# A change to a kernel

A Trainium2 kernel in Tile. Each change is traced through the code before it is run; then its result is given, and at the end why.

## The inputs

The reference program's inputs, by name, type and shape:

~~~text
x: float32 [8, 100, 512]
ctx_1024: float32 [8, 722, 512]
L0_attn_Wi: float32 [512, 512]
L0_attn_bi: float32 [512]
L0_attn_Wg: float32 [512, 512]
L0_attn_bg: float32 [512]
L0_attn_Wo: float32 [512, 512]
L0_attn_bo: float32 [512]
L0_xattn_gamma_media: float32 [512]
L0_xattn_beta_media: float32 [512]
L0_xattn_gamma_lat: float32 [512]
L0_xattn_beta_lat: float32 [512]
L0_xattn_Wq: float32 [512, 1024]
L0_xattn_bq: float32 [1024]
L0_xattn_Wkv: float32 [512, 2048]
L0_xattn_bkv: float32 [2048]
L0_xattn_Wo: float32 [1024, 512]
L0_xattn_bo: float32 [512]
L0_ffn_Wr: float32 [512, 8]
L0_ffn_br: float32 [8]
L0_ffn_W1: float32 [8, 512, 2048]
L0_ffn_W2: float32 [8, 2048, 512]
~~~

## The kernel

This version passes the check below. Parts that the changes do not touch are left out, as marked.

~~~python
from contextlib import ExitStack, nullcontext
import concourse.bass as bass
import concourse.tile as tile
from concourse import mybir
from concourse.masks import make_identity
from concourse._compat import with_exitstack
F32 = mybir.dt.float32
FR = mybir.dt.float32r
F16 = mybir.dt.float16
I32 = mybir.dt.int32
U32 = mybir.dt.uint32
AF = mybir.ActivationFunctionType
# ... lines 13 to 16 left out
P = 128
B, TQ, D = 8, 100, 512
NT = B * TQ
KD = D // P
M = 722
S = M + TQ
# ... lines 23 to 28 left out
ROWS = H * TQ
NMORE = 6
HALF = 384, 416
NTT = 7
GROUPS = (0, (128, 128)), (256, (128, 128)), (512, (128, 128, 32))
MANUAL = {mybir.EngineType.PE, mybir.EngineType.DVE, mybir.EngineType.Activation}
class Rows:
    def __init__(me, kern, u, j):
        me.kern, me.nc = kern, kern.nc
        me.u, me.j, me.n = u, j, GROUPS[u % 3][1][j]
        me.c = slice(j * P, j * P + me.n)
    def products(me):
        u, j, n, q, xt = me.u, me.j, me.n, me.kern.qs[me.u], me.kern.xts[me.u // 3]
        sp = me.kern.big(f"s{u}_{j}")
        for i, (k0, k1) in enumerate(((0, 512), (512, S))):
# ... lines 44 to 53 left out
        me.s = sp.rearrange("p a c -> p (a c)")[:, :S]
        me.a = me.kern.ap.tile([P, 950], F32, tag="a", name=f"a{u}_{j}")
# ... lines 56 to 59 left out
    def fold_low(me):
        n = me.n
        me.nc.vector.tensor_tensor(me.a[:n, :S], me.s[:n], me.a[:n, :S], ALU.add)
        me.s = me.a[:, :S]
    def max(me):
        n = me.n
        me.mx = me.kern.small.tile([P, 1], F32, tag="mx", name="mx")[:n]
        me.sm = me.kern.small.tile([P, 1], F32, tag="sm", name="sm")[:n]
        me.nc.vector.tensor_reduce(me.mx, me.s[:n], AX.X, ALU.max)
        me.nc.vector.tensor_scalar(me.mx, me.mx, -SCALE, None, ALU.mult)
    def exp(me):
        me.nc.scalar.activation(me.a[:me.n, :S], me.s[:me.n], AF.Exp, bias=me.mx, scale=SCALE, accum_out=me.sm)
# ... lines 72 to 76 left out
    def turn(me):
        n = me.n
        me.t = {}
        for k0, k1 in ((0, 4), (4, 7)) if n == P else ((0, 7),):
            t = me.kern.tr(f"at{me.u}_{me.j}_{k0}")
            if n < P:
                t = t.rearrange("p k n -> p (k n)")[:, :NKT * n].rearrange("p (k n) -> p k n", n=n)
            for k in range(k0, k1):
                me.nc.tensor.transpose(t[:, k - k0, :n], me.a[:n, k * P:(k + 1) * P], me.kern.ident[:n, :n])
            me.t[k0] = t[:, :k1 - k0, :n]
    def high(me, k0, k1):
        me.nc.scalar.copy(me.at[0][:, k0:k1, me.c], me.t[k0])
    def low(me, k0, k1):
        me.nc.vector.tensor_tensor(me.at[1][:, k0:k1, me.c], me.t[k0], me.at[0][:, k0:k1, me.c].bitcast(F32), ALU.subtract)
    def put(me, k0, k1):
        me.high(k0, k1)
        me.low(k0, k1)
class Norm:
    def __init__(me, kern, x, n, twice=False):
        me.kern, me.nc, me.x, me.n, me.twice = kern, kern.nc, x, n, twice
    def stats(me):
        me.st = me.kern.small.tile([P, 6], F32, tag="st", name="st")[:me.n]
        me.nc.vector.bn_stats(me.st, me.x)
    def rstd(me):
        me.mv = me.kern.small.tile([P, 2], F32, tag="mv", name="mv")[:me.n]
        me.r = me.kern.small.tile([P, 1], F32, tag="r", name="r")[:me.n]
        me.nc.vector.bn_aggr(me.mv, me.st)
        if me.twice:
            me.nc.vector.tensor_scalar(me.r, me.mv[:, 1:2], 1.0 + EPS, EPS * EPS, ALU.mult, ALU.add)
        else:
            me.nc.vector.tensor_scalar(me.r, me.mv[:, 1:2], EPS, None, ALU.add)
        me.nc.gpsimd.tensor_tensor(me.r, me.r, me.kern.mhalf[:me.n, :1], ALU.pow)
    def plain(me):
        me.nc.vector.tensor_scalar(me.x, me.x, me.mv[:, 0:1], me.r, ALU.subtract, ALU.mult)
    def center(me, out, g):
        me.out = out
        me.nc.vector.scalar_tensor_tensor(out, me.x, me.mv[:, 0:1], g, ALU.subtract, ALU.mult)
    def scale(me, b):
        me.nc.vector.scalar_tensor_tensor(me.out, me.out, me.r, b, ALU.mult, ALU.add)
class Turn:
    def __init__(me, kern, hi, lo, src, parts, name, acc=False):
        me.kern, me.hi, me.lo, me.src, me.n, me.name, me.acc = kern, hi, lo, src, parts, name, acc
    def turn(me):
        t = me.kern.acc(me.name).rearrange("p (k n) -> p k n", n=P) if me.acc else me.kern.tr(me.name)
        for k in range(KD):
            me.kern.nc.tensor.transpose(t[:, k, :me.n], me.src[:, k * P:(k + 1) * P], me.kern.ident[:me.n, :me.n])
        me.t = t[:, :, :me.n]
    def high(me):
        me.kern.nc.scalar.copy(me.hi, me.t)
    def low(me):
        me.kern.nc.vector.tensor_tensor(me.lo, me.t, me.hi.bitcast(F32), ALU.subtract)
    def put(me):
        me.turn()
        me.high()
        me.low()
class Prep:
    def __init__(me, kern, kt):
        me.kern, me.kt, me.n = kern, kt, min(P, M - kt * P)
        me.norm = Norm(kern, kern.raws[0, kt][:me.n], me.n)
    def stats(me):
        me.norm.stats()
        me.norm.rstd()
        me.norm.center(me.norm.x, me.kern.gm[:me.n])
    def scale(me):
        me.norm.scale(me.kern.bm[:me.n])
    def put(me):
        me.kern.media_turn(0, me.kt).put()
class Kern:
    def __init__(self, ctx, tc, io):
        self.tc, self.nc, self.io = tc, tc.nc, io
        nc = tc.nc
        self.const = ctx.enter_context(tc.tile_pool(name="const", bufs=1))
        self.dram = ctx.enter_context(tc.tile_pool(name="scratch", bufs=1, space=DRAM))
        self.ps = ctx.enter_context(tc.tile_pool(name="ps", bufs=2, space=PSUM))
        self.small = ctx.enter_context(tc.tile_pool(name="small", bufs=4))
# ... lines 152 to 156 left out
    def pools(self, st):
        return lambda n, bufs, side="left": st.enter_context(
            self.tc.tile_pool(name=n, bufs=bufs, side=side, reuse_waits="tile"))
    def big(self, name):
        return self.ps.tile([P, 2, 512], F32, tag="big", name=name)
    def acc(self, name):
        return self.ps.tile([P, 512], F32, tag="acc", name=name)
    def tr(self, name):
        return self.ps.tile([P, 4, P], F32, tag="tr", name=name)
    def split(self, hi, lo, src):
        self.nc.scalar.copy(hi, src)
        self.nc.vector.tensor_tensor(lo, src, hi.bitcast(F32), ALU.subtract)
    def mm3(self, out, pairs, late=False):
# ... lines 170 to 173 left out
        for q, (i, j) in enumerate(todo):
            (ah, al), (bh, bl) = pairs[i]
            a, b = ((al, bh), (ah, bl), (ah, bh))[j]
            self.nc.tensor.matmul(out, a, b, start=(q == 0), stop=(q == 3 * n - 1))
    def rows_bcast(self, pool, src, n, parts, name):
        t = pool.tile([parts, n], F32, name=name)
        self.nc.sync.dma_start(t, src.rearrange("(o n) -> o n", o=1).to_broadcast([parts, n]))
        return t
    def rstd(self, out, var, n, parts):
        self.nc.vector.tensor_scalar(out, var, EPS, None, ALU.add)
        self.nc.gpsimd.tensor_tensor(out, out, self.mhalf[:parts, :n], ALU.pow)
    def stats(self, mv, src, parts):
        st = self.small.tile([P, 6], F32, tag="st", name="st")
        self.nc.vector.bn_stats(st[:parts], src)
        self.nc.vector.bn_aggr(mv, st[:parts])
    def weight_raw(self, raws, i, src, name):
        raw = raws[i % len(raws)].tile([P, 4, 512], F32, tag="wraw", name=name + "_raw")
        self.nc.sync.dma_start(raw, src)
        return raw
    def weight_pair(self, splits, i, name):
        return [splits[i % len(splits)].tile([P, 4, 512], FR, tag=t, name=f"{name}_{t[1:]}") for t in ("whi", "wlo")]
    def phase_ab(self, cst):
        nc, tc, io = self.nc, self.tc, self.io
        self.x1d = self.dram.tile([B, TQ, D], F32, name="x1d")
        self.lnd = self.dram.tile([2, B, TQ, D], F32, name="lnd")
        self.lntd = self.dram.tile([2, B, P, KD, TQ], F32, name="lntd")
        self.qpd = [self.dram.tile([P, KD, 4, ROWS], F32, name=f"qpd{i}") for i in range(2)]
        with ExitStack() as st:
            pool = self.pools(st)
            one, t2, wp = pool("ab1", 1), pool("abt", 3), pool("abw", 3)
            a2s, ast = st.enter_context(ExitStack()), st.enter_context(ExitStack())
            a2 = self.pools(a2s)("a2", 2, "right")
            wa = self.pools(ast)("wa", 1, "right")
            def col(src, n, name):
                t = one.tile([P, n], F32, name=name)
                nc.scalar.dma_start(t, src.rearrange("(t p) -> p t", p=P), allow_slow_non_contiguous=True)
# ... lines 210 to 219 stand in the diff
                    eng.tensor_tensor(me.lo[i], me.raw[i], me.hi[i].bitcast(F32), ALU.subtract)
            def piece(w, et, name):
                t = [wa.tile([P, KD, 256], FR, name=f"{name}_{i}") for i in range(2)]
                return Weight([t[0]], [t[1]], [io[w][:, et * 256:(et + 1) * 256].rearrange("(k p) e -> p k e", p=P)], name)
            def weight(src, name):
                hi = wp.tile([P, 4, 512], FR, tag="whi", name=name + "_hi")
                lo = wp.tile([P, 4, 512], FR, tag="wlo", name=name + "_lo")
                k = [slice(0, 2), slice(2, 4)]
                w = Weight([hi[:, i, :] for i in k], [lo[:, i, :] for i in k], [src[:, i, :] for i in k], name)
                w.all = hi, lo
                return w
            def split(w):
                for i in range(2):
                    w.high(i)
                    w.low(i)
            xnT = [one.tile([P, KD, NT], FR, tag=f"T{i}", name=f"xnT{i}") for i in range(2)]
            def load_x(p):
                x = a2.tile([TQ, 2, D], F32, tag="x", bufs=3, name=f"x{p}")
                nc.sync.dma_start(x, io["x"][2 * p:2 * p + 2].rearrange("b t d -> t b d"))
                return x
            xs = [load_x(0), load_x(1)]
            bg, bi = col(io["bg"], 4, "bg"), col(io["bi"], 4, "bi")
            wg, wi = [], []
# ... lines 243 to 261 stand in the diff
                def products(me):
                    e, et = slice(me.et % 2 * P, (me.et % 2 + 1) * P), me.et
                    me.pt = self.big(f"ug{me.hf}{et}")
                    for i, w in ((1, wg[et // 2]), (0, wi[et // 2])):
                        self.mm3(me.pt[:, i, :400], [((w.hi[0][:, k, e], w.lo[0][:, k, e]), (xnT[0][:, k, me.c], xnT[1][:, k, me.c])) for k in range(KD)], late=True)
                def scan(me):
                    pt, et = me.pt, me.et
                    g = a2.tile([P, 2, 400], F32, tag="g", name=f"g{me.hf}{et}")
                    g, u = g[:, 0, :], g[:, 1, :]
                    nc.scalar.activation(g, pt[:, 1, :400], AF.Sigmoid, bias=bg[:, et:et + 1])
                    nc.vector.tensor_scalar(u, g, -1.0, 1.0, ALU.mult, ALU.add)
                    nc.vector.scalar_tensor_tensor(u, pt[:, 0, :400], bi[:, et:et + 1], u, ALU.add, ALU.mult)
                    nc.vector.memset(g.rearrange("p (b t) -> p b t", t=TQ)[:, :, 0:1], 0.0)
                    me.h = a2.tile([P, 400], F32, tag="h", name=f"h{me.hf}{et}")
                    nc.vector.tensor_tensor_scan(me.h, g, u, 0.0, ALU.mult, ALU.add)
                def split(me):
                    t = hT[me.et // 2]
                    self.split(t[0][:, me.et % 2, me.c], t[1][:, me.et % 2, me.c], me.h)
            class Latents:
                def __init__(me, b):
                    me.b, me.c = b, slice(b * TQ, (b + 1) * TQ)
# ... lines 283 to 305 stand in the diff
                    me.t = Turn(self, lnT[0][:, :, me.c], lnT[1][:, :, me.c], me.y, TQ, f"lnp{me.b}")
                    me.t.put()
                def rows(me):
                    b = me.b
                    t = a2.tile([TQ, 2, D], FR, tag="x", bufs=3, name=f"ln_{b}")
                    t = [t[:, 0, :], t[:, 1, :]]
                    nc.scalar.copy(t[0], me.y)
                    nc.vector.tensor_tensor(t[1], me.y, t[0].bitcast(F32), ALU.subtract)
                    for i in range(2):
                        nc.sync.dma_start(self.lnd[i, b], t[i].bitcast(F32))
                        nc.sync.dma_start(self.lntd[i, b], lnT[i][:, :, me.c].bitcast(F32))
            hT = [[t2.tile([P, 2, NT], FR, tag=f"h{i}", name=f"hT{i}_{p}") for i in range(2)] for p in range(2)]
            lnT = []
            wqk = {}
            qTs = {}
            def qk_weights(hh):
                cw = slice(hh * 512, hh * 512 + 512)
                wqk[hh] = (weight(io["Wq"][:, cw].rearrange("(k p) e -> p k e", p=P), f"wq{hh}"),
                           weight(io["WkT"][cw, :].rearrange("(h p) d -> p h d", p=P), f"wk{hh}"))
            class Heads:
                def __init__(me, hp, hf):
                    me.hp, me.c = hp, slice(hf * 400, hf * 400 + 400)
                    me.name = f"q{hp}_{hf}"
                def products(me):
                    hp, c, w = me.hp, me.c, wqk[me.hp // 2][0].all
                    if hp not in qTs or c.start == 0:
                        qTs[hp] = [t2.tile([P, 2, NT], FR, tag=f"h{i}", name=f"qT{i}_{hp}") for i in range(2)]
                    me.pt = self.big(me.name)
                    for j in range(2):
                        e = slice((2 * hp + j) % 4 * P, ((2 * hp + j) % 4 + 1) * P)
                        self.mm3(me.pt[:, j, :400], [((w[0][:, k, e], w[1][:, k, e]), (lnT[0][:, k, c], lnT[1][:, k, c])) for k in range(KD)])
                def split(me):
                    q = qTs[me.hp]
                    for j in range(2):
                        h = 2 * me.hp + j
                        nc.scalar.activation(q[0][:, j, me.c], me.pt[:, j, :400], AF.Identity, bias=bq[:, h:h + 1])
                        nc.vector.scalar_tensor_tensor(q[1][:, j, me.c], me.pt[:, j, :400], bq[:, h:h + 1], q[0][:, j, me.c].bitcast(F32), ALU.add, ALU.subtract)
            def q_heads(hp, hf):
                q = Heads(hp, hf)
                q.products()
                q.split()
            def q_keys(hp, hf, between=()):
                c = slice(hf * 400, hf * 400 + 400)
                w, q = wqk[hp // 2][1].all, qTs[hp]
                for dt in range(KD):
                    d = slice(dt * P, (dt + 1) * P)
                    if dt % 2:
                        pt = [self.acc(f"qp{hp}{dt}{hf}{j}") for j in range(2)]
                    else:
                        pt = self.big(f"qp{hp}{dt}{hf}")
                        pt = [pt[:, j, :] for j in range(2)]
                    stg = sp.tile([P, 4, 2, TQ], F32, tag="s", name=f"stg{hp}{dt}{hf}")
                    for j in range(2):
                        h = (2 * hp + j) % 4
                        self.mm3(pt[j][:, :400], [((w[0][:, h, d], w[1][:, h, d]), (q[0][:, j, c], q[1][:, j, c]))])
                    for j in range(2):
                        eng = nc.scalar.copy if j else nc.vector.tensor_copy
                        eng(stg[:, :, j, :], pt[j][:, :400].rearrange("p (b q) -> p b q", q=TQ))
                    nc.sync.dma_start(self.qpd[hf][:, dt, :, hp * 200:(hp + 1) * 200], stg.rearrange("p b j q -> p b (j q)"))
                    for f in between[dt:dt + 1]:
                        f()
# ... lines 367 to 376 stand in the diff
                wg[0].high(0)
                wg[0].low(0, nc.gpsimd)
                for b in range(4):
# ... lines 380 to 404 stand in the diff
                for b in (4, 5):
# ... lines 406 to 411 stand in the diff
                    ins[b].plain()
                G[0, 1].split()
                for b in (6, 7):
# ... lines 415 to 504 stand in the diff
                q_heads(3, 0)
                q_keys(2, 0, [pre[2].stats, pre[2].scale, pre[3].stats, pre[3].scale])
                pre[2].put()
                pre[3].put()
                q_keys(3, 0, [pre[4].stats, pre[4].scale, pre[5].stats, pre[5].scale])
                q_heads(2, 1)
                pre[4].put()
                pre[5].put()
                q_heads(3, 1)
                raw = one.tile([P, KD, NT], F32, tag="T1", name="qraw0")
                self.load_queries(0, raw)
                self.load_queries(1)
                q_keys(1, 1)
                self.split_queries(0, one.tile([P, KD, NT], FR, tag="T0", name="q_0"), raw)
                r0, r1 = self.first_rows = [Rows(self, 0, j) for j in range(2)]
                r0.products()
                r0.max()
                r0.exp()
                r1.products()
                r0.divide()
                q_keys(2, 1, [r1.max, r1.exp, r1.divide])
                q_keys(3, 1)
    def media(self, cst):
# ... lines 528 to 530 left out
        self.gm = self.rows_bcast(gb, self.io["gm"], D, P, "gm")
        self.bm = self.rows_bcast(gb, self.io["bm"], D, P, "bm")
        self.raws, self.xts, self.qs, self.qraws = {}, {}, {}, {}
    def load_rows(self, b):
        for kt in range(6):
            n = min(P, M - kt * P)
            self.raws[b, kt] = self.rawp.tile([P, D], F32, tag="raw", name=f"raw{b}_{kt}")
            self.nc.sync.dma_start(self.raws[b, kt][:n], self.io["ctx"][b, kt * P:kt * P + n, :])
    def load_latents(self, b):
        self.xts[b] = [(self.xtb if b % 2 else self.xta).tile([P, KD, S], FR, tag=f"xt{i}", name=f"xt{i}_{b}") for i in range(2)]
        for i in range(2):
            self.nc.sync.dma_start(self.xts[b][i][:, :, M:].bitcast(F32), self.lntd[i, b])
    def load(self, b):
        self.load_latents(b)
        self.load_rows(b)
    def load_queries(self, u, raw=None):
        r0, rows = GROUPS[u % 3]
        n = sum(rows)
        if raw is None:
            raw = self.qraws[u] = (self.qrp if u % 2 else self.qp).tile([P, KD, 288], F32, tag="qraw", bufs=1, name=f"qraw{u}")
        self.nc.sync.dma_start(raw[:, :, :n], self.qpd[u // 12][:, :, u // 3 % 4, r0:r0 + n])
    def split_queries(self, u, t, raw):
        n = sum(GROUPS[u % 3][1])
        self.nc.scalar.copy(t[:, :, :n], raw[:, :, :n])
        self.nc.vector.tensor_tensor(t[:, :, 320:576], raw[:, :, :256], t[:, :, :256].bitcast(F32), ALU.subtract)
        if n > 256:
            self.nc.vector.tensor_tensor(t[:, :, 288:320], raw[:, :, 256:288], t[:, :, 256:288].bitcast(F32), ALU.subtract)
        self.qs[u] = t
    def media_turn(self, b, kt):
        n = min(P, M - kt * P)
        c = slice(kt * P, kt * P + n)
        return Turn(self, self.xts[b][0][:, :, c], self.xts[b][1][:, :, c], self.raws[b, kt][:n], n, f"xp{b}_{kt}")
    def phase_c(self, cst):
        nc, tc, io = self.nc, self.tc, self.io
        self.otd = [self.dram.tile([P, KD, H, n], F32, name=f"otd{i}") for i, n in enumerate(HALF)]
        with ExitStack() as st:
            pool = self.pools(st)
            self.xtb, self.qp, two, xnp, otp, one = pool("cxtb", 1), pool("cq", 2), pool("c2", 2), pool("cxn", 9), pool("cot", 2), pool("c1", 1)
            self.init_slots(one)
            raws, xts, xns = self.raws, self.xts, {}
            def keys(b, kt):
                if kt == 6:
                    n = S - 6 * P
                    t = xnp.tile([P, D], FR, tag="x6", bufs=2, name=f"x6_{b}")
# ... lines 575 to 579 left out
                t = [xnp.tile([P, D], FR, tag=f"xn{i}", name=f"xn{i}_{b}_{kt}") for i in range(2)]
# ... lines 581 to 591 left out
            def queries(u):
                if u not in self.qraws:
                    self.load_queries(u)
                self.split_queries(u, self.qp.tile([P, KD, 576], FR, tag="q", name=f"q_{u}"), self.qraws.pop(u))
            class Values:
# ... lines 597 to 600 left out
                def products(me, dt):
                    at, n = me.at, me.n
                    d = slice(dt * P, (dt + 1) * P)
                    o = me.o[dt] = self.acc(f"o{me.u}_{dt}")[:, :n]
                    for kt in range(6):
                        x = xns[me.b, kt]
                        nc.tensor.matmul(o, x[1][:, d], at[0][:, kt, :n], start=(kt == 0), stop=False)
                        nc.tensor.matmul(o, x[0][:, d], at[1][:, kt, :n], start=False, stop=False)
                        nc.tensor.matmul(o, x[0][:, d], at[0][:, kt, :n], start=False, stop=False)
                    x = xns[me.b, 6]
                    nc.tensor.matmul(o, x[:118, d], at[0][:118, 6, :n], start=False, stop=False)
                    nc.tensor.matmul(o, x[:54, d], at[1][:54, 6, :n], start=False, stop=True)
                def copy(me, dt):
                    (nc.scalar.copy if dt % 2 else nc.vector.tensor_copy)(me.ot[:, dt, :me.n], me.o[dt])
                    if dt == KD - 1 and me.u < 3 * B - 1:
                        me.store()
                def store(me):
                    r0, t0 = GROUPS[me.u % 3][0], me.b * TQ
                    cut = min(max(HALF[0] - t0, 0), TQ)
                    for half, a, z in ((0, 0, cut), (1, cut, TQ)):
                        off, runs = t0 - half * HALF[0], []
                        for h in range(H):
                            q0, q1 = max(a, r0 - h * TQ), min(z, r0 + me.n - h * TQ)
                            if q0 >= q1:
                                continue
                            if runs and runs[-1][2:] == (q0, q1) and r0 <= runs[-1][0] * TQ and (h + 1) * TQ <= r0 + me.n:
                                runs[-1] = (runs[-1][0], h + 1, q0, q1)
                            else:
                                runs.append((h, h + 1, q0, q1))
                        for h0, h1, q0, q1 in runs:
                            dst = self.otd[half][:, :, h0:h1, off + q0:off + q1]
                            if h1 - h0 == 1:
                                o = h0 * TQ - r0
                                nc.sync.dma_start(dst[:, :, 0, :], me.ot[:, :, o + q0:o + q1])
                            else:
                                o = h0 * TQ - r0
                                src = me.ot[:, :, o:o + (h1 - h0) * TQ].rearrange("p k (h q) -> p k h q", q=TQ)
                                for k in range(KD):
                                    nc.sync.dma_start(dst[:, k], src[:, k, :, q0:q1])
            class Norms:
                def __init__(me, u):
                    b = u // 3 + 1
                    me.tiles = [(raws[b, kt], min(P, M - kt * P)) for kt in range(u % 3 * 2, u % 3 * 2 + 2)] if b < B else []
                def stats(me):
                    if not me.tiles:
                        return
                    me.mv = self.small.tile([P, 2, 2], F32, tag="mv2", name="mv2")
                    me.r = self.small.tile([P, 2], F32, tag="r2", name="r2")
                    st = self.small.tile([P, 2, 6], F32, tag="st2", name="st2")
                    n = min(n for x, n in me.tiles)
                    for i, (x, n) in enumerate(me.tiles):
                        nc.vector.bn_stats(st[:n, i, :], x[:n])
                    for i, (x, n) in enumerate(me.tiles):
                        nc.vector.bn_aggr(me.mv[:n, i, :], st[:n, i, :])
                    if n == P:
                        self.rstd(me.r, me.mv[:, :, 1], 2, P)
                    else:
                        for i, (x, n) in enumerate(me.tiles):
                            self.rstd(me.r[:n, i:i + 1], me.mv[:n, i, 1:2], 1, n)
                def center(me):
                    for i, (x, n) in enumerate(me.tiles):
                        nc.vector.scalar_tensor_tensor(x[:n], x[:n], me.mv[:n, i, 0:1], self.gm[:n], ALU.subtract, ALU.mult)
                def scale(me):
                    for i, (x, n) in enumerate(me.tiles):
                        nc.vector.scalar_tensor_tensor(x[:n], x[:n], me.r[:n, i:i + 1], self.bm[:n], ALU.mult, ALU.add)
            def turn_media(u, i):
                b = u // 3 + 1
                if b < B:
                    self.media_turn(b, u % 3 * 2 + i).put()
            def unit(u, v, norm):
                b = u // 3
                if u % 3 == 0 and b + 1 < B:
                    self.load_latents(b + 1)
                if (u + 1) % 3 == 0 and b + 2 < B:
# ... lines 675 to 678 left out
                at = [two.tile([P, NKT, 288], FR, tag=f"at{i}", name=f"at{i}_{u}") for i in range(2)]
# ... lines 680 to 683 left out
                if not u:
                    queries(1)
                    r[0].turn()
# ... lines 687 to 695 left out
                if u > 1:
                    norm.scale()
                    norm = Norms(u + 1)
                r[0].products()
                r[0].max()
                if u == 1:
                    self.first_rows[1].turn()
# ... lines 703 to 708 left out
                r[1].products()
                if u == 1:
                    norm.stats()
                    norm.center()
# ... lines 713 to 717 left out
                if len(r) == 2:
                    v.products(0)
                    r[0].turn()
                    r[0].high(0, 4)
                    r[1].divide()
                    r[0].low(0, 4)
                    r[0].high(4, 7)
                    r[0].low(4, 7)
                else:
                    r[1].divide()
                    r[2].products()
                    r[2].fold_high()
                    v.products(0)
                    r[0].turn()
                    r[2].fold_low()
                    r[2].max()
                    r[0].high(0, 4)
                    r[0].high(4, 7)
                    r[2].exp()
                    r[0].low(0, 4)
                    r[0].low(4, 7)
                v.copy(0)
                if u == 1:
                    norm.scale()
                    norm = Norms(2)
                v.products(1)
                if len(r) == 3:
                    r[2].divide()
                if u > 1:
                    norm.stats()
                r[1].turn()
# ... lines 749 to 751 left out
                if u > 1:
                    norm.center()
                v.products(2)
                if u + 1 < 3 * B:
                    queries(u + 1)
                if u == 1:
                    norm.stats()
                    norm.center()
                if len(r) == 3:
                    r[2].turn()
                    r[2].put(0, 7)
                if u == 1:
                    v.products(3)
# ... lines 765 to 776 left out
            norm = Norms(0)
# ... lines 778 to 780 left out
            with tc.manual_schedule(engines=MANUAL):
                for u in range(3 * B):
                    at, norm = unit(u, v, norm)
# ... lines 784 to 788 left out
    def load_consts(self):
        nc, io, c = self.nc, self.io, self.const
# ... lines 791 to 795 left out
    def init_slots(self, one):
        nc = self.nc
        W, NO = D + 4, 6
# ... lines 799 to 810 left out
    def phase_de(self):
        nc, tc, io = self.nc, self.tc, self.io
        NO, W = 6, D + 4
        with ExitStack() as st:
# ... lines 815 to 820 left out
            one = pool("e1", 1)
# ... lines 822 to 825 left out
            xs = one.tile([P, NTT, W], F32, name="xs")
            slot = one.tile([P, NTT], U32, name="slot")
            self.oslot = one.tile([P, NTT], U32, name="oslot")
            self.own = one.tile([P, NTT], U32, name="own")
            wp = (raws, splits)
# ... lines 831 to 833 left out
    def dense(self, wp, xs, slot, eo, nov, more):
        nc, tc, io = self.nc, self.tc, self.io
        W, NO, V = D + 4, 6, nc.vector
        with ExitStack() as st:
# ... lines 838 to 840 left out
            def load(i):
                half, h = i // H, i % H
                n = HALF[half]
                raws[half, h] = []
                for j in range(2):
                    t = orp.tile([P, 2, HALF[1]], F32, tag="oraw", name=f"oraw{half}{h}{j}")[:, :, :n]
                    self.before = nc.sync.dma_start(t, self.otd[half][:, 2 * j:2 * j + 2, h, :]).ins
                    raws[half, h].append(t)
            def weight(i, src, name):
                raw = wp[0][i % 2].tile([P, 4, 512], F32, tag="wraw", name=name + "_raw")
                nc.sync.dma_start(raw, src)
                hi = wp[1][i].tile([P, 4, 512], FR, tag="whi", name=name + "_hi")
                lo = wp[1][i].tile([P, 4, 512], FR, tag="wlo", name=name + "_lo")
# ... lines 854 to 865 left out
            wo = []
# ... lines 867 to 893 left out
            ovs, ots, acc, ox, x1, xrT, ys, prs, lgs, e128 = ({} for _ in range(10))
            rows = lambda t: min(P, NT - t * P)
            def turn_in(half, h):
                n, src = HALF[half], raws.pop((half, h))
# ... lines 898 to 933 left out
            def add(t):
                n, (ps, x) = rows(t), ox[t]
                row = xs[:n, t, :]
                V.tensor_tensor(row[:, :D], x, ps[:n, 0, :], ALU.add)
                if t + 2 < NTT:
                    load_x1(t + 2)
                mv = small.tile([P, 2], F32, tag="mv", name="mv")[:n]
                self.stats(mv, row[:, :D], n)
                self.rstd(row[:, D + 3:], mv[:, 1:2], 1, n)
                V.scalar_tensor_tensor(row[:, D + 2:D + 3], mv[:, 0:1], -1.0, row[:, D + 3:], ALU.mult, ALU.mult)
            def turn(t):
                n = rows(t)
                ps = self.tr(f"xr{t}")
                for k in range(KD):
                    nc.tensor.transpose(ps[:, k, :n], xs[:n, t, k * P:(k + 1) * P], self.ident[:n, :n])
                xrT[t] = two.tile([P, KD, P], F32, tag="xrT", bufs=1, name=f"xrT{t}")
                nc.scalar.copy(xrT[t][:, :, :n], ps[:, :, :n])
# ... lines 951 to 1170 left out
    def experts(self, wp, xs, slot, eo, nov):
        nc, tc, io = self.nc, self.tc, self.io
        W = D + 4
        with ExitStack() as st:
# ... lines 1175 to 1178 left out
            def load(j, end):
                for n in range(self.nw, min(j + 8, end)):
                    i, c = n // 8, n % 8
                    if i >= NE and i not in expert_of:
                        expert_of[i] = nc.values_load(eo[0:1, i - NE:i - NE + 1], engines=sp, min_val=0, max_val=NE - 1)
                    w = io["W1" if c < 4 else "W2"]
                    w = w[i] if i < NE else w[bass.ds(expert_of[i], 1)].rearrange("o d f -> (o d) f")
                    w = w[:, c * 512:(c + 1) * 512] if c < 4 else w[(c - 4) * 512:(c - 3) * 512, :]
                    raws[n] = self.weight_raw(wp[0], n, w.rearrange("(k p) f -> p k f", p=P), f"w{n}")
                    self.nw = n + 1
            splits = dict(enumerate(self.first[1]))
            def split(j, end):
                for n in range(self.ns, min(j + 1, end)):
                    load(n, end)
                    hi, lo = splits[n] = self.weight_pair(wp[1], n, f"w{n}")
                    raw = raws.pop(n)
                    self.split(hi, lo, raw)
                    self.ns = n + 1
            rows = {}
# ... lines 1198 to 1214 left out
            def block(i, xT, nxt, last):
                hT, hs, out, end = {}, {}, None, 8 * (last + 1)
                def turn(c):
                    t = [two.tile([P, 4, P], FR, tag=f"hT{c}{j}", bufs=1, name=f"hT{j}_{i}_{c}") for j in range(2)]
                    Turn(self, t[0], t[1], hs[c], P, f"hx{i}_{c}").put()
                    hT[c] = t
# ... lines 1221 to 1241 left out
                for c in range(4):
# ... lines 1243 to 1252 left out
                    for k in range(4):
                        ah, al, bh, bl = hT[c][0][:, k, :], hT[c][1][:, k, :], w[0][:, k, :], w[1][:, k, :]
# ... lines 1255 to 1294 left out
def kernel(**inputs):
# ... lines 1296 to 1314 left out
    arrays, io = {}, {}
    for name, v in host.items():
        v = np.ascontiguousarray(v)
        arrays["in_" + name] = v
        io[name] = nc.dram_tensor("in_" + name, v.shape, mybir.dt.from_np(v.dtype), kind="ExternalInput").ap()
    io["out"] = nc.dram_tensor("out", (NT, D), F32, kind="ExternalOutput").ap()
# ... lines 1321 to 1324 left out
~~~

## The check

Each version is built for the chip and then run in the instruction-level simulator with its race detector on. The run must end, and the outputs must be finite and agree with the reference within bounds. A version can fail by a data race, a semaphore race, a deadlock, NaN or inf, wrong values, a read of memory that it has not written, or a refusal by the build. The simulator fills memory that was never written with NaN and refuses most reads of bytes that still belong to an earlier tile. Tile gives a tile its slot at its first write; tiles of one tag take their slots in the order in which the code first writes them, while other ready work may be reordered; a deadlock over slots is found when the kernel is built.

## Change 1, to the kernel above

~~~diff
--- before.py
+++ after.py
@@ -210,10 +210,10 @@
                 return t
             class Weight:
                 def __init__(me, hi, lo, parts, name):
-                    me.hi, me.lo, me.raw = hi, lo, []
-                    for i, src in enumerate(parts):
-                        me.raw.append(wp.tile([P] + list(src.shape[1:]), F32, tag="wraw", name=f"{name}_raw{i}"))
-                        nc.sync.dma_start(me.raw[i], src)
+                    me.hi, me.lo, me.src, me.name, me.raw = hi, lo, parts, name, {}
+                def load(me, i):
+                    me.raw[i] = wp.tile([P] + list(me.src[i].shape[1:]), F32, tag="wraw", name=f"{me.name}_raw{i}")
+                    nc.sync.dma_start(me.raw[i], me.src[i])
                 def high(me, i):
                     nc.scalar.copy(me.hi[i], me.raw[i])
                 def low(me, i, eng=nc.vector):
@@ -243,19 +243,21 @@
             for et in range(2):
                 wg.append(piece("WgT", et, f"wg{et}"))
                 wi.append(piece("WiT", et, f"wi{et}"))
-            xs += [load_x(2), load_x(3)]
-            ins = [Norm(self, xs[b // 2][:, b % 2, :], TQ) for b in range(B)]
-            turns = []
-            for b in range(B):
+            wg[0].load(0)
+            wi[0].load(0)
+            wg[1].load(0)
+            xs.append(load_x(2))
+            ins, turns = {}, {}
+            def prepare(b):
+                ins[b] = Norm(self, xs[b // 2][:, b % 2, :], TQ)
                 c = slice(b * TQ, (b + 1) * TQ)
-                turns.append(Turn(self, xnT[0][:, :, c], xnT[1][:, :, c], ins[b].x, TQ, f"xnp{b}", acc=b in (2, 3)))
+                turns[b] = Turn(self, xnT[0][:, :, c], xnT[1][:, :, c], ins[b].x, TQ, f"xnp{b}", acc=b in (2, 3))
             wo = weight(io["WoT"].rearrange("(k p) e -> p k e", p=P), "wo")
             bq = col(io["bq"], H, "bq")
-            bo = self.rows_bcast(one, io["bo"], D, TQ, "bo")
-            gl = self.rows_bcast(one, io["gl"], D, TQ, "gl")
-            bl = self.rows_bcast(one, io["bl"], D, TQ, "bl")
-            box = self.rows_bcast(one, io["box"], D, TQ, "box")
-            hT = [[t2.tile([P, 2, NT], FR, tag=f"h{i}", name=f"hT{i}_{p}") for i in range(2)] for p in range(2)]
+            bo, gl, bl, box = (one.tile([TQ, D], F32, name=n) for n in ("bo", "gl", "bl", "box"))
+            def consts():
+                for t, n in ((bo, "bo"), (gl, "gl"), (bl, "bl"), (box, "box")):
+                    nc.sync.dma_start(t, io[n].rearrange("(o n) -> o n", o=1).to_broadcast([TQ, D]))
             class Gate:
                 def __init__(me, hf, et):
                     me.hf, me.et, me.c = hf, et, slice(hf * 400, hf * 400 + 400)
@@ -283,23 +285,27 @@
                 def load(me):
                     me.x = a2.tile([TQ, D], F32, tag="xr", bufs=3, name=f"xr{me.b}")
                     nc.sync.dma_start(me.x, io["x"][me.b])
+                def bias(me):
                     nc.gpsimd.tensor_tensor(me.x, me.x, bo, ALU.add)
                 def products(me):
                     c, w = me.c, wo.all
                     me.o = self.acc(f"o{me.b}")
                     self.mm3(me.o[:TQ], [((hT[k // 2][0][:, k % 2, c], hT[k // 2][1][:, k % 2, c]), (w[0][:, k, :], w[1][:, k, :])) for k in range(KD)])
-                def norm(me):
-                    b = me.b
+                def add(me):
                     nc.vector.tensor_tensor(me.x, me.x, me.o[:TQ], ALU.add)
-                    n = Norm(self, me.x, TQ, twice=True)
-                    n.stats()
-                    n.rstd()
-                    me.y = a2.tile([TQ, D], F32, tag="y", bufs=3, name=f"lat{b}")
-                    n.center(me.y, gl)
-                    n.scale(bl)
-                    z = a2.tile([TQ, D], F32, tag="z", bufs=1, name=f"x1_{b}")
+                    me.norm = Norm(self, me.x, TQ, twice=True)
+                def stats(me):
+                    me.norm.stats()
+                def rstd(me):
+                    me.norm.rstd()
+                def center(me):
+                    me.y = a2.tile([TQ, D], F32, tag="y", bufs=4, name=f"lat{me.b}")
+                    me.norm.center(me.y, gl)
+                def scale(me):
+                    me.norm.scale(bl)
+                    z = a2.tile([TQ, D], F32, tag="z", bufs=1, name=f"x1_{me.b}")
                     nc.gpsimd.tensor_tensor(z, me.x, box, ALU.add)
-                    nc.sync.dma_start(self.x1d[b], z)
+                    nc.sync.dma_start(self.x1d[me.b], z)
                 def turn(me):
                     if not lnT:
                         lnT.extend(one.tile([P, KD, NT], FR, tag=f"T{i}", name=f"lnT{i}") for i in range(2))
@@ -367,10 +373,12 @@
             G = {(hf, et): Gate(hf, et) for hf in range(2) for et in range(4)}
             L = [Latents(b) for b in range(B)]
             qk_weights(0)
+            wq0, wk0 = wqk[0]
             Q = {hp: Heads(hp, 0) for hp in range(2)}
-            with tc.manual_schedule(engines=MANUAL | {mybir.EngineType.Pool}):
+            with tc.manual_schedule(engines=MANUAL | {mybir.EngineType.Pool, mybir.EngineType.SP}):
                 for b in (0, 2):
                     for i in (b, b + 1):
+                        prepare(i)
                         ins[i].stats()
                     for i in (b, b + 1):
                         ins[i].rstd()
@@ -380,25 +388,33 @@
                     ins[b].plain()
                     turns[b].turn()
                     turns[b].high()
+                wi[1].load(0)
+                xs.append(load_x(3))
                 for b in range(4):
                     turns[b].low()
                 wi[0].high(0)
                 wi[0].low(0)
+                wo.load(0)
                 G[0, 0].products()
                 wg[1].high(0)
                 wg[1].low(0)
+                wo.load(1)
                 for b in (4, 5):
+                    prepare(b)
                     ins[b].stats()
                 for b in (4, 5):
                     ins[b].rstd()
                 wi[1].high(0)
                 wi[1].low(0, nc.gpsimd)
+                wq0.load(0)
+                consts()
                 G[0, 0].scan()
                 G[0, 1].products()
                 for b in (4, 5):
                     ins[b].plain()
                 G[0, 0].split()
                 for b in (6, 7):
+                    prepare(b)
                     ins[b].stats()
                 for b in (6, 7):
                     ins[b].rstd()
@@ -406,6 +422,9 @@
                     turns[b].put()
                 wo.high(0)
                 wo.low(0, nc.gpsimd)
+                wq0.load(1)
+                L[0].load()
+                L[1].load()
                 G[0, 1].scan()
                 G[0, 2].products()
                 for b in (6, 7):
@@ -415,90 +434,136 @@
                     turns[b].put()
                 wo.high(1)
                 wo.low(1, nc.gpsimd)
+                wk0.load(0)
                 G[0, 2].scan()
                 G[0, 3].products()
                 G[0, 2].split()
-                for i in range(2):
-                    wqk[0][0].high(i)
-                    wqk[0][0].low(i, nc.gpsimd)
+                wq0.high(0)
+                wq0.low(0, nc.gpsimd)
+                wk0.load(1)
+                L[0].bias()
+                L[1].bias()
                 G[1, 0].products()
                 G[0, 3].scan()
                 G[0, 3].split()
-                L[0].load()
+                wq0.high(1)
+                wq0.low(1, nc.gpsimd)
+                L[2].load()
                 L[0].products()
                 G[1, 0].scan()
                 G[1, 0].split()
-                wqk[0][1].high(0)
-                wqk[0][1].low(0, nc.gpsimd)
+                wk0.high(0)
+                wk0.low(0, nc.gpsimd)
                 G[1, 1].products()
-                L[0].norm()
-                L[1].load()
+                L[0].add()
+                L[0].stats()
+                L[0].rstd()
+                L[0].center()
+                L[0].scale()
                 L[1].products()
                 G[1, 1].scan()
                 G[1, 1].split()
-                wqk[0][1].high(1)
-                wqk[0][1].low(1, nc.gpsimd)
+                wk0.high(1)
+                L[2].bias()
                 G[1, 2].products()
-                L[1].norm()
-                L[2].load()
+                L[1].add()
+                L[1].stats()
+                L[1].rstd()
+                wk0.low(1, nc.gpsimd)
+                L[1].center()
+                L[1].scale()
+                L[3].load()
                 G[1, 3].products()
+                L[3].bias()
                 G[1, 2].scan()
                 G[1, 2].split()
-                L[3].load()
                 L[0].turn()
+                L[4].load()
+                L[0].rows()
                 L[2].products()
+                L[4].bias()
                 G[1, 3].scan()
+                L[2].add()
+                L[2].stats()
                 G[1, 3].split()
-                L[0].rows()
+                L[2].rstd()
+                L[2].center()
                 L[1].turn()
+                L[2].scale()
                 L[3].products()
-                L[2].norm()
-                L[4].load()
+                L[5].load()
+                L[3].add()
+                L[3].stats()
+                L[3].rstd()
                 L[4].products()
-                L[3].norm()
+                L[3].center()
+                L[2].turn()
+                L[3].scale()
+                L[3].turn()
                 L[1].rows()
-                L[2].turn()
-                L[5].load()
                 L[5].products()
-                L[3].turn()
+                L[5].bias()
                 L[6].load()
                 Q[0].products()
-                L[4].norm()
+                L[4].add()
+                L[4].stats()
+                L[5].add()
+                L[4].rstd()
+                L[5].stats()
+                L[4].center()
+                L[5].rstd()
                 L[2].rows()
-                L[5].norm()
+                L[4].scale()
+                L[5].center()
+                L[6].bias()
+                L[5].scale()
+                L[7].load()
+                L[6].products()
+                Q[0].split()
+                L[4].turn()
                 L[3].rows()
-                L[7].load()
-                Q[0].split()
-                L[6].products()
-                L[4].turn()
+                L[7].products()
+                L[7].bias()
+                L[5].turn()
+                L[6].add()
+                L[6].stats()
+                L[7].add()
+                L[6].rstd()
+                L[7].stats()
+                L[6].center()
+                L[7].rstd()
                 L[4].rows()
-                L[7].products()
-                L[5].turn()
+                L[6].scale()
+                L[7].center()
+                L[7].scale()
+                Q[1].products()
+                L[6].turn()
+                L[7].turn()
                 L[5].rows()
-                L[6].norm()
-                Q[1].products()
-                L[7].norm()
-                L[6].turn()
                 Q[1].split()
-                L[6].rows()
                 ast.close()
                 sp = pool("stg", 4)
                 qk_weights(1)
-                q_keys(0, 0, [L[7].turn, L[7].rows])
+                wq1, wk1 = wqk[1]
+                wq1.load(0)
+                wq1.load(1)
+                q_keys(0, 0, [L[6].rows, L[7].rows])
                 a2s.close()
                 self.media(cst)
                 self.load(0)
+                wk1.load(0)
+                wk1.load(1)
                 pre = [Prep(self, kt) for kt in range(6)]
                 q_keys(1, 0)
                 for i in range(2):
-                    wqk[1][0].high(i)
-                    wqk[1][0].low(i)
+                    wq1.high(i)
+                    wq1.low(i)
                 q_heads(0, 1)
                 q_heads(1, 1)
                 q_keys(0, 1, [pre[0].stats, pre[0].scale, pre[1].stats, pre[1].scale])
                 for i in range(2):
-                    wqk[1][1].high(i)
-                    wqk[1][1].low(i, nc.gpsimd)
+                    wk1.high(i)
+                    wk1.low(i, nc.gpsimd)
                 q_heads(2, 0)
                 pre[0].put()
                 pre[1].put()
~~~

### Trace

**Step 1. The hunks, in order.**
- Hunk 1: `Weight.__init__` stops allocating and loading. A new `load(i)` allocates tag `wraw` (pool `abw`, 3 slots of 4096 B per partition) and issues the SP DMA.
- Hunk 2: `wg[0]`, `wi[0]`, `wg[1]` and `load_x(2)` load before the block. `prepare(b)` fills the dicts `ins` and `turns`. `bo, gl, bl, box` become tiles filled by `consts()`. One of two `hT` definitions goes.
- Hunk 3: `Latents.norm` becomes `add/stats/rstd/center/scale`. `bias` leaves `load`. Tag `y` goes from 3 to 4 slots.
- Hunk 4: SP joins the manually ordered engines, and `prepare(i)` runs in the first loop.
- Hunks 5 and 6: loads, `prepare`, `consts` and early `L` loads are placed.
- Hunk 7: the latent schedule is reordered around PSUM tags `acc`, `big`, `tr`, and the `wq1`/`wk1` loads are placed.

**Step 2. Names and first writes.** `prepare(4)` reads `xs[2]`, appended before the block. `prepare(6)` reads `xs[3]`, appended by `xs.append(load_x(3))`, well before it. `for b in range(4)` uses `turns[0..3]`, all prepared by the `(0, 2)` loop. The surviving `hT = [[t2.tile(...` stands after `Latents` and before the block, and its closures run later. `me.norm` on `Latents` is now an attribute with no method of that name left.

**Step 3. Do the four constant tiles share one slot?** `one` has one buffer, and the tiles come from a generator with only `name=n`. `piece` makes eight simultaneously live tiles in `wa` (bufs 1) with only distinct names, so distinct names already give distinct slots. `consts()` precedes `L[0].bias()` and every `center(gl)`, `scale(bl)` and `box` add.

**Step 4. `wraw`, 3 slots, SP in code order.** Loads: wg0, wi0, wg1, wi1, wo0, wo1, wq0.0, wq0.1, wk0.0, wk0.1, wq1.0, wq1.1, wk1.0, wk1.1.
- wi1 needs wg0; `wg[0].high(0)` and `low` precede.
- wo0 needs wi0 and wo1 needs wg1; both splits precede.
- wq0.0 needs wi1; `wi[1].low` precedes. wq0.1 and wk0.0 follow `wo.low(0)` and `wo.low(1)`.
- wk0.1 follows `wq0.low(0)`. wq1.0, wq1.1 and wk1.0 need wq0.1, wk0.0 and wk0.1, all split earlier.
- wk1.1 needs wq1.0, whose `wq1.high(0)` and `wq1.low(0)` are written later.

Every half loads before its `high`, for instance `wq0.load(1)` before `wq0.high(1)`.

**Step 5. Does wk1.1 deadlock SP?** SP stops at `wk1.load(1)` until ACT and DVE run the first `wq1` split. Before it they run `q_keys(1, 0)`. That call writes four `stg` tiles; the tag has 4 slots, held by `q_keys(0, 0)`, whose four output DMAs precede `wk1.load(1)` on SP. Its own DMAs sit behind the blocked load, but nobody before `wq1.low(0)` needs them. The `wq1` raw loads are also earlier on SP. `whi` and `wlo` (3 slots: wo, wq0, wk0) give wq1 wo's slot, last read by `L[7].products()`. So the wait is forward but acyclic. `q_keys(0, 1)` needs the `q_keys(1, 0)` DMAs, released by then.

The six `raw` loads of `self.load(0)` stand before it too. With fewer than six slots they would wait on `pre[0].put()` and then close a cycle through `stg`. The `rawp` size is left out; this stays open and is not guessed.

**Step 6. Tag `x`, 3 slots.** `load_x(3)` takes x0's slot, whose last readers are `turns[0].turn()` and `turns[1].turn()`, both before it; `low` reads PSUM and `hi` only. ln0, ln1, ln2 take x1, x2, x3. ln3 takes ln0's slot after its DMA, which is earlier on SP. Later ones repeat the pattern.

**Step 7. `xr`, `y`, `z` and the small tags.** `L[3].load` needs xr0, last touched by the Pool add in `L[0].scale`, earlier. `L[4].load` follows `L[1].scale`; `L[5].load` follows `L[2].scale`; `L[6].load` follows `L[3].scale`; `L[7].load` follows `L[4].scale`. For `y`, center 4 follows rows 0, 5 follows rows 1, 6 follows rows 2, and 7 follows rows 3. `z` has one slot, and each refill waits only for an earlier DMA. At most four `mv` and `r` tiles live, during the first four norms, against 4 slots; the latents overlap two at a time. Every `bias` lies between its `load` and its `add`.

**Step 8. PSUM.** `big`, 2 slots: G10 is produced after G02's scan, G12 after G10's, G13 after G11's. Q0 follows G12's scan, and Q1 follows G13's. `acc`, 2 slots: L4 and L5 are produced with L3 added already. L6 and L7 follow `L[4].add` and `L[5].add`. `q_keys` takes its `acc` pair after `L[7].add`. `tr` users in the block, turns 0 and 1 apart, drain in place through `high` and `low`. No PE instruction waits on a reader placed later.

**Step 9. Data readiness.** `L[0].products` follows `G[0, 3].split`. `L[4].products` follows `G[1, 3].split`. `L[0].turn` first writes `T0/T1` over `xnT`, whose last reader `G[1, 3].products()` is earlier. `Q[0].products` reads columns 0–399, and turns 0–3 precede. `Q[1].split` reuses hT[0]'s slot after `L[7].products`. All turns follow their `scale`, and all `rows` follow their `turn`; rows 6 and 7 run inside `q_keys(0, 0, ...)` before `a2s.close()`. The `lntd` read in `self.load(0)` follows `L[0].rows`.

**Step 10. Space.** In bytes per partition: a2 = 12288+6400+3200+6144+8192+2048 = 38272; wa 32768; ab1 about 33856; abt 38400; abw 61440. The sum is 204736 against about 212,800, leaving about 8,100. The small pool takes about 2 KiB. The constant pool's lines are left out, though the printed growth is 2048 only. No overflow follows from what is visible.

**Step 11. Engine rules.** `low(..., nc.gpsimd)` and `bias` touch SBUF only; the Trainium skill's PSUM page bars GpSimd from PSUM, and `add`, which reads PSUM, is on `nc.vector`. The `add`-to-`stats` chain on VectorE is ordered by Tile's semaphores, since both name `me.x`. The broadcast DMAs keep their former shape.

**Step 12. Weighing.** No certain fault was found. The riskiest new access is `wk1.load(1)` in a fixed SP queue. It is closed by `sp = pool("stg", 4)`, which lets `q_keys(1, 0)` finish without the DMAs behind it. Deadlock through hidden slot counts comes next, then space. The forecast is a pass.

Verdict before the run: it passes the check (chance of passing: 80 in 100).

### Result

The version passed the check.

## Why change 1 passed

A near version deadlocked:

~~~text
DeadlockException: Deadlock detected!
Tile xr4_633 (needed by I-634, InstDMACopy from kernel.py::287) is waiting for a slot of tag 'xr' of pool 'a2' (bufs=3); all of that tag's slots are held by xr1_328, xr2_460, xr3_587.
Tile x1_1_585 (needed by I-586, InstTensorTensor from kernel.py::307) is waiting for a slot of tag 'z' of pool 'a2' (bufs=1); all of that tag's slots are held by x1_0_522.
If the tiles on a line above must be live at the same time, raise bufs= for their tag or give some of them another tag.
  line 1386, in kernel: with tile.TileContext(nc) as tc:
~~~

From that version to this one:

~~~diff
--- before.py
+++ after.py
@@ -304,6 +304,7 @@
                 def scale(me):
                     me.norm.scale(bl)
-                    me.z = a2.tile([TQ, D], F32, tag="z", bufs=1, name=f"x1_{me.b}")
-                    nc.gpsimd.tensor_tensor(me.z, me.x, box, ALU.add)
+                    z = a2.tile([TQ, D], F32, tag="z", bufs=1, name=f"x1_{me.b}")
+                    nc.gpsimd.tensor_tensor(z, me.x, box, ALU.add)
+                    nc.sync.dma_start(self.x1d[me.b], z)
                 def turn(me):
                     if not lnT:
@@ -313,5 +314,4 @@
                 def rows(me):
                     b = me.b
-                    nc.sync.dma_start(self.x1d[b], me.z)
                     t = a2.tile([TQ, 2, D], FR, tag="x", bufs=3, name=f"ln_{b}")
                     t = [t[:, 0, :], t[:, 1, :]]
~~~

The tightest place is tag `z`, one slot, beside tag `xr`, three slots, with SP in fixed order. `L[4].load()` takes the slot of `xr1`, whose last reader is the Pool add in `L[1].scale()`. That add writes `z`, so it first needs the store of batch 0's `z` to finish. In this version `nc.sync.dma_start(self.x1d[me.b], z)` stands in `scale`, so that store is on SP ahead of `L[4].load()`, and every refill of `z` waits only for an earlier DMA.

The near version kept `me.z` and stored it in `rows`. The schedule writes `L[4].load()` and then `L[0].rows()`. SP therefore stood at the load of xr4_633, which needed xr1_328 released by the add of `L[1].scale()`. The add, I-586, needed the slot held by x1_0_522, and its store was queued on SP behind that load. The message names both tiles and both holders; that the store sat behind the load follows from the code order. The deciding rule comes from the code and the message: on a manually ordered queue, a slot's releasing DMA must not stand behind an instruction that needs that slot's next writer. Tile found the cycle while building, so nothing reached a chip.

The trace in hindsight. The forecast was right. Step 7 decided it: "each refill waits only for an earlier DMA", together with "`L[4].load` follows `L[1].scale`". Step 12 ranked `wk1.load(1)` as the riskiest access; the near run shows that the `z` store was at least as close to a cycle, and step 7 had closed it in a clause. The pass settles the open `rawp` size in step 5 and the unprinted constant pool in step 10, as far as the build and simulator go. The loop headers that steps 2 and 6 lean on are all printed, in the listing or in the diff.

To carry over. When a DMA queue becomes manually ordered, check for each single-slot staging tile that the store releasing it is issued before any load on that queue whose slot is freed by the tile's next writer.
